# A change to a kernel

A Trainium2 kernel in raw Bass. Each change is traced through the code before it is run; then its result is given, and at the end why.

## The inputs

The reference program's inputs, by name, type and shape:

~~~text
x: float32 [8, 512, 512]
ctx_1024: float32 [8, 512, 512]
fside_1x16xSxS2_0: float32 [1, 16, 512, 512]
mask_Bx1xSxS2_ik1: int32 [8, 1, 512, 512]
L0_xattn_Wq: float32 [512, 512]
L0_xattn_bq: float32 [512]
L0_xattn_Wk: float32 [512, 512]
L0_xattn_bk: float32 [512]
L0_xattn_Wv: float32 [512, 512]
L0_xattn_bv: float32 [512]
L0_xattn_Wo: float32 [512, 512]
L0_xattn_bo: float32 [512]
L0_ffn_W1: float32 [2048, 512]
L0_ffn_W2: float32 [512, 2048]
L0_ffn_ln_g: float32 [512]
L0_ffn_ln_b: float32 [512]
L0_ffn_router_W: float32 [256, 512]
L0_ffn_router_b: float32 [256]
L0_ffn_raw_U: float32 [256, 512]
L0_ffn_raw_V: float32 [256, 512]
L0_ffn_gamma: float32 [1, 1, 512]
~~~

## The kernel

This version passes the check below. Parts that the changes do not touch are left out, as marked.

~~~python
from contextlib import ExitStack
import concourse.bass as bass
from concourse import mybir
P = 128
F32 = mybir.dt.float32
F32R = mybir.dt.float32r
I32 = mybir.dt.int32
ALU = mybir.AluOpType
ACT = mybir.ActivationFunctionType
AX_X = mybir.AxisListType.X
PASSES = ((0, 0), (0, 1), (1, 0))
B, S, D, H = 8, 512, 512, 16
DK = D // H
NT = S // P
NC = D // P
# ... lines 16 to 19 left out
NB = 256
NL = NB // P
LN_EPS = 1e-5
# ... lines 23 to 26 left out
def build(nc, x, ctxT, bias, mask, WqT, bq, WkT, bk, WvT, bv, WoT, bo, W1T, W2T,
          ln_g, ln_b, rWT, rb, rawU, rawV, gamma, out):
    qh_d, ql_d, kh_d, kl_d = (
        nc.dram_tensor(n, (NC * B, P, S), F32, kind="Internal").ap() for n in ("qh_d", "ql_d", "kh_d", "kl_d"))
    v_d = nc.dram_tensor("v_d", (NC * B, S, HG * VW), F32, kind="Internal").ap()
    pos_d = nc.dram_tensor("pos_d", (B, S, S), F32, kind="Internal").ap()
    att_d = nc.dram_tensor("att_d", (NC * B, S, P), F32, kind="Internal").ap()
    part_d = nc.dram_tensor("part_d", (B, S, D), F32, kind="Internal").ap()
    zh_d, zl_d = (nc.dram_tensor(n, (B, P, NC, S), F32, kind="Internal").ap() for n in ("zh_d", "zl_d"))
    with ExitStack() as top:
        ident = top.enter_context(nc.sbuf_tensor("ident", [P, P], F32))
        ones = top.enter_context(nc.sbuf_tensor("ones", [P, P], F32))
        neg_half = top.enter_context(nc.sbuf_tensor("neg_half", [P, NT], F32))
# ... lines 40 to 46 stand in the diff
    return ap.rearrange("(t p) n -> p t n", p=P)
def need(eng, semaphore, count):
    if not isinstance(count, int) or count > 0:
        eng.wait_ge(semaphore, count)
def gate(eng, passed):
    eng.sem_inc(passed, 1)
def behind(g, j, lag, steps, rounds):
    if j - lag >= 0:
        return None if isinstance(g, int) and g == rounds else (g, j - lag)
    return None if isinstance(g, int) and g == 0 else (g - 1, j - lag + steps)
def walk_rounds(eng, step, last, steps, rounds):
    for j in range(steps):
        step(0, j, True)
    with eng.Fori(1, rounds) as g:
        for j in range(steps):
            step(g, j, True)
    for j in range(last):
        step(rounds, j, False)
def project(nc, ident, ones, neg_half, x, ctxT, mask, WqT, bq, WkT, bk, WvT, bv,
            qh_d, ql_d, kh_d, kl_d, v_d, pos_d):
    NPJ = 3 * NC
    NPB = 4
    NTB = 3
    with ExitStack() as ctx:
        def sb(name, shape, dt=F32):
            return ctx.enter_context(nc.sbuf_tensor("p_" + name, shape, dt))
        def sem(name):
            return ctx.enter_context(nc.semaphore("p_" + name))
# ... lines 75 to 95 left out
        stats = sb("stats", [P, NT, 6])
        mv = sb("mv", [P, NT, 2])
        var_e = sb("var_e", [P, NT])
        rstd = sb("rstd", [P, NT])
        ps_t = ctx.enter_context(nc.psum_tensor("p_ps_t", [P, NTB, S], F32))
        ps_j = ctx.enter_context(nc.psum_tensor("p_ps_j", [P, NPB, D], F32))
        ps_f = ctx.enter_context(nc.psum_tensor("p_ps_f", [P, S], F32))
# ... lines 103 to 105 left out
        x_in, c_in, m_in = sem("x_in"), sem("c_in"), sem("m_in")
        raw_in = [x_in, c_in, m_in]
        w_high, w_low = sem("w_high"), sem("w_low")
        pos_done, min_done, fac_done, cols_done = sem("pos_done"), sem("min_done"), sem("fac_done"), sem("cols_done")
        stats_done, mv_done, var_done, rstd_done, xn_done = (
            sem("stats_done"), sem("mv_done"), sem("var_done"), sem("rstd_done"), sem("xn_done"))
# ... lines 112 to 120 left out
        passed = sem("passed")
# ... lines 122 to 132 left out
            def load(b, seen):
                sp.wait_ge(w_low, 3)
                if seen:
                    sp.wait_ge(xn_done, NT * b)
                    sp.wait_ge(x_in, 16 * b + 16)
                sp.dma_start(x_raw[:, :, :], tokens(x[b])).then_inc(x_in, 16)
                if seen:
                    sp.wait_ge(cT_low, b)
                sp.dma_start(c_raw[:, :, :], tokens(ctxT[b])).then_inc(c_in, 16)
                if seen:
                    sp.wait_ge(pos_done, b)
                sp.dma_start(m_raw[:, :, :], tokens(mask[b])).then_inc(m_in, 16)
            def store(b):
                sp.wait_ge(pos_done, b + 1)
                sp.dma_start(tokens(pos_d[b]), pos[:, :, :]).then_inc(pos_out, 16)
                sp.wait_ge(q_high, NC * (b + 1))
                sp.wait_ge(q_low, NC * (b + 1))
                for n, dst in ((0, qh_d), (1, ql_d)):
                    sp.dma_start(dst.rearrange("(c b) p n -> b p c n", c=NC)[b],
                                 qk[n][:, :, :].bitcast(F32)).then_inc(qk_out, 16)
                sp.wait_ge(bank_free, NPB + NPJ * b + 2 * NC)
                for n, dst in ((2, kh_d), (3, kl_d)):
                    sp.dma_start(dst.rearrange("(c b) p n -> b p c n", c=NC)[b],
                                 qk[n][:, :, :].bitcast(F32)).then_inc(qk_out, 16)
                sp.wait_ge(v_high, NT * (b + 1))
                sp.wait_ge(v_low, NT * (b + 1))
                for c in range(NC):
                    sp.dma_start(tokens(v_d[B * c + b]),
                                 v_s[:, :, c * HG * VW:(c + 1) * HG * VW].bitcast(F32)).then_inc(v_out, 16)
# ... lines 162 to 326 left out
def attend(nc, ident, bias, qh_d, ql_d, kh_d, kl_d, v_d, pos_d, att_d):
# ... lines 328 to 332 left out
    NE = 4
    NP = 4
# ... lines 335 to 337 left out
    with ExitStack() as ctx:
        def sb(name, shape, dt=F32):
            return ctx.enter_context(nc.sbuf_tensor("a_" + name, shape, dt))
        def sem(name):
            return ctx.enter_context(nc.semaphore("a_" + name))
# ... lines 343 to 357 left out
        ps_t = ctx.enter_context(nc.psum_tensor("a_ps_t", [P, 2, S], F32))
        ps_o = ctx.enter_context(nc.psum_tensor("a_ps_o", [P, 2, S], F32))
        ps_c = ctx.enter_context(nc.psum_tensor("a_ps_c", [P, NT, 2 * DK + 1], F32))
# ... lines 361 to 364 left out
        scored, summed, exped, turned, high, low, pv_done = (
            sem("scored"), sem("summed"), sem("exped"), sem("turned"), sem("high"), sem("low"), sem("pv_done"))
        o_copied, turned_back, inverted, y_done = sem("o_copied"), sem("turned_back"), sem("inverted"), sem("y_done")
        y_out = [sem("y_out0"), sem("y_out1")]
        passed = sem("passed")
# ... lines 370 to 372 left out
        def walk(eng, step, last):
            walk_rounds(eng, step, last, TR, ROUNDS)
# ... lines 375 to 377 left out
            def load(g, j):
                n = 2 * g + j
                for t, (q_d, k_d) in enumerate(((qh_d, kh_d), (qh_d, kl_d), (ql_d, kh_d), (ql_d, kl_d))):
                    rows = slice(DK * t, DK * (t + 1))
                    sp.dma_start(q4[rows, j, :, :].bitcast(F32), q_d[n].rearrange("(i p) n -> p i n", p=DK)) \
                        .then_inc(qkv_in[j], 16)
                    sp.dma_start(k4[rows, j, :, :].bitcast(F32), k_d[n].rearrange("(i p) n -> p i n", p=DK)) \
                        .then_inc(qkv_in[j], 16)
                sp.dma_start(v[:, j, :, :].bitcast(F32), tokens(v_d[n])).then_inc(qkv_in[j], 16)
            def load_pos(g, j):
                sp.dma_start(pos[:, j, :, :], tokens(pos_d[g % (B // 2) * 2 + j])).then_inc(pos_in[j], 16)
            def store(g, j):
                sp.wait_ge(y_done, UR * g + HG * (j + 1))
                sp.dma_start(tokens(att_d[2 * g + j]), y[:, j, :, :]).then_inc(y_out[j], 16)
# ... lines 392 to 443 left out
        def _(pe):
            def step(g, j, more):
# ... lines 446 to 471 left out
                if at := lagged(g, j, TURN):
# ... lines 473 to 475 left out
                    for kt in range(NT):
                        last = pe.transpose(ps_t[:, at[1] % 2, kt * P:(kt + 1) * P],
                                            pr[:, at[1] % NE, kt * P:(kt + 1) * P], ident[:, :])
                    last.then_inc(turned, 1)
            walk(pe, step, BACK)
        @block.vector
        def _(dve):
            dve.sem_inc(summed, NN)
            def step(g, j, more):
                if more:
# ... lines 486 to 490 left out
                    dve.tensor_tensor_reduce(sc[:, j % NE, :], ps_s[:, j % NS, :], nbm[:, j % NN, :], 1.0, 3.0e38,
                                             ALU.add, ALU.min, nmax[:, j % NE:j % NE + 1]).then_inc(summed, 1)
                if at := lagged(g, j, LOW):
                    n = TR * at[0] + at[1]
                    dve.wait_ge(high, n + 1)
                    dve.tensor_tensor(out=turned_tile(pT_l, at), in0=bank(at),
                                      in1=turned_tile(pT_h, at).bitcast(F32), op=ALU.subtract).then_inc(low, 1)
                if (at := lagged(g, j, NORM)) and at[1] % NT == NT - 1:
                    b, i, _, u = tile(at)
# ... lines 500 to 504 left out
                    dve.tensor_tensor(out=o_low[:, u % 2, :, :], in0=ps_c[:, :, 0:DK], in1=o_low[:, u % 2, :, :],
                                      op=ALU.add).then_inc(inverted, 1)
                    dve.wait_ge(inverted, 2 * n + 2)
                    dve.wait_ge(y_out[b], 16 * at[0] + 16)
                    dve.tensor_tensor(out=y[:, b, :, i * DK:(i + 1) * DK], in0=o_low[:, u % 2, :, :],
                                      in1=rsum[:, u % 2, :].rearrange("p (t o) -> p t o", o=1).broadcast_to([P, NT, DK]),
                                      op=ALU.mult).then_inc(y_done, 1)
            walk(dve, step, NORM)
        @block.scalar
        def _(act):
            def step(g, j, more):
                if more:
                    n = TR * g + j
                    act.wait_ge(summed, NN + n + 1)
                    need(act, turned, n - NE + 1)
                    act.activation(pr[:, j % NE, :], sc[:, j % NE, :], ACT.Exp, scale=-1.0,
                                   bias=nmax[:, j % NE:j % NE + 1]).then_inc(exped, 1)
                if at := lagged(g, j, HIGH):
                    n = TR * at[0] + at[1]
                    act.wait_ge(turned, n + 1)
                    if at[1] % NT == 0:
                        need(act, pv_done, n - (NP - 1) * NT)
                    act.activation(turned_tile(pT_h, at), bank(at), ACT.Copy).then_inc(high, 1)
                if (at := lagged(g, j, OUT)) and at[1] % NT == NT - 1:
                    u = at[1] // NT
                    n = UR * at[0] + u
                    act.wait_ge(pv_done, TR * at[0] + at[1] + 1)
# ... lines 532 to 657 stand in the diff
            dve.wait_ge(lat_max, 1)
# ... lines 659 to 726 stand in the diff
                gate(dve, passed)
                for t in range(NT):
                    dve.match_replace(sel[:, t, :], top[:, t, :], rc[:, t, :], -1.0e30).then_inc(rep_done, 1)
# ... lines 730 to 751 stand in the diff
                dve.wait_ge(den_done, b + 1)
                dve.reciprocal(coef[:, :], coef[:, :]).then_inc(dinv_done, 1)
                dve.wait_ge(dinv_done, b + 1)
# ... lines 755 to 843 stand in the diff
    STEPS = 2 * NF
    ROUNDS = B // 2
    with ExitStack() as ctx:
        def sb(name, shape, dt=F32):
            return ctx.enter_context(nc.sbuf_tensor("f_" + name, shape, dt))
        def sem(name):
            return ctx.enter_context(nc.semaphore("f_" + name))
        w1 = [sb("w1_h", [P, NC, FF], F32R), sb("w1_l", [P, NC, FF], F32R)]
        w2 = [sb("w2_h", [P, NF, D], F32R), sb("w2_l", [P, NF, D], F32R)]
        zT = [sb("zT_h", [P, 2, NC, S], F32R), sb("zT_l", [P, 2, NC, S], F32R)]
        part = sb("part", [P, NT, D])
        y = sb("y", [P, NT, D])
        g_f = sb("g_f", [P, NG, S])
        g_h, g_l = sb("g_h", [P, NG, S], F32R), sb("g_l", [P, NG, S], F32R)
        ps_h = ctx.enter_context(nc.psum_tensor("f_ps_h", [P, NG, S], F32))
        ps_y = ctx.enter_context(nc.psum_tensor("f_ps_y", [P, NT, D], F32))
        stage_in = [sem("stage_in0"), sem("stage_in1")]
        w_high, w_low = sem("w_high"), sem("w_low")
# ... lines 862 to 872 left out
        def placed(n, w):
            _, kind, m = pieces[n]
# ... lines 875 to 877 left out
        def _(sp):
            for n, (src, _, _) in enumerate(pieces):
                need(sp, w_low, n - 1)
                sp.dma_start(staged(n), src).then_inc(stage_in[n % 2], 16)
            sp.wait_ge(w_low, len(pieces))
            sp.sem_inc(y_out, 16)
            def load(g, j):
                for h, z_d in enumerate((zh_d, zl_d)):
                    sp.dma_start(zT[h][:, j, :, :].bitcast(F32), z_d[2 * g + j]).then_inc(z_in[j], 16)
            def load_part(b):
                sp.dma_start(part[:, :, :], tokens(part_d[b])).then_inc(part_in, 16)
            def store(b):
                sp.wait_ge(y_done, NT * (b + 1))
                sp.dma_start(tokens(out[b]), y[:, :, :]).then_inc(y_out, 16)
# ... lines 892 to 921 left out
        def _(dve):
            for n in range(len(pieces)):
# ... lines 924 to 926 left out
                dve.wait_ge(w_high, n + 1)
                dve.tensor_tensor(out=placed(n, kind[1]), in0=staged(n), in1=placed(n, kind[0]).bitcast(F32),
                                  op=ALU.subtract).then_inc(w_low, 1)
# ... lines 930 to 945 left out
        def _(pe):
            pe.wait_ge(w_low, len(pieces))
            def step(g, j, more):
                if more:
# ... lines 950 to 954 left out
                    passes = [(w1[x][:, k, fs], zT[y][:, b, k, :]) for k in range(NC) for x, y in PASSES]
                    for m, (w, a) in enumerate(passes):
                        last = pe.matmul(ps_h[:, j % NG, :], w, a, start=m == 0, stop=m == len(passes) - 1)
                    last.then_inc(hidden, 1)
                if at := behind(g, j, LAG, STEPS, ROUNDS):
# ... lines 960 to 962 left out
                    for t in range(NT):
                        if f == 0:
                            need(pe, y_done, NT * (b - 1) + t + 1)
                        gs = [a[:, at[1] % NG, t * P:(t + 1) * P] for a in (g_h, g_l)]
                        for m, (x, y) in enumerate(PASSES):
                            last = pe.matmul(ps_y[:, t, :], gs[x], w2[y][:, f, :],
                                             start=f == 0 and m == 0, stop=f == NF - 1 and m == 2)
                    last.then_inc(g_used, 1)
            walk_rounds(pe, step, LAG, STEPS, ROUNDS)
INPUTS = ("x", "ctxT", "bias", "mask", "WqT", "bq", "WkT", "bk", "WvT", "bv", "WoT", "bo", "W1T", "W2T",
          "ln_g", "ln_b", "rWT", "rb", "rawU", "rawV", "gamma")
def kernel(x, ctx_1024, fside_1x16xSxS2_0, mask_Bx1xSxS2_ik1, L0_xattn_Wq, L0_xattn_bq, L0_xattn_Wk, L0_xattn_bk,
           L0_xattn_Wv, L0_xattn_bv, L0_xattn_Wo, L0_xattn_bo, L0_ffn_W1, L0_ffn_W2, L0_ffn_ln_g, L0_ffn_ln_b,
           L0_ffn_router_W, L0_ffn_router_b, L0_ffn_raw_U, L0_ffn_raw_V, L0_ffn_gamma):
    import numpy as np
    import concourse.bacc as bacc
    from concourse.bass_utils import run_bass_kernel_spmd
    given = {
        "x": x, "ctxT": np.asarray(ctx_1024).transpose(0, 2, 1), "bias": fside_1x16xSxS2_0,
# ... lines 982 to 988 stand in the diff
    nc = bacc.Bacc("TRN2", target_bir_lowering=False, num_devices=1)
    arrays, aps = {}, []
    for name in INPUTS:
        a = np.ascontiguousarray(given[name])
        arrays["in_" + name] = a
        aps.append(nc.dram_tensor("in_" + name, a.shape, mybir.dt.from_np(a.dtype), kind="ExternalInput").ap())
    out = nc.dram_tensor("out_x", (B, S, D), F32, kind="ExternalOutput").ap()
    build(nc, *aps, out)
    result = run_bass_kernel_spmd(nc, [arrays], core_ids=[0])
    return result.results[0]["out_x"]
~~~

## The check

Each version is built for the chip and then run in the instruction-level simulator with its race detector on. The run must end, and the outputs must be finite and agree with the reference within bounds. A version can fail by a data race, a semaphore race, a deadlock, NaN or inf, wrong values, a read of memory that it has not written, or a refusal by the build. The simulator fills memory that was never written with NaN and refuses most reads of bytes that still belong to an earlier tile. The race detector takes semaphore waits and drains, with what follows from them, as order. Queue order serves between TensorE's matmuls and transposes, except in the row-tile case below; on another engine it does not order a compute instruction's write after an earlier compute instruction's read, whatever the distance. It also counts as data races, when nothing orders them, two engines on one PSUM bank and 32-partition quadrant, reads included; two matmuls from different row tiles of one tiling mode into one bank and quadrant; and two Pool instructions in which different Q7 cores both read or both write the same 16 partitions, the cores being counted from each operand's start partition. A wait on an engine's compute instruction covers its earlier compute instructions. Most reads of SBUF or PSUM bytes last written under another tensor's name are refused, padding included.

## Change 1, to the kernel above

~~~diff
--- before.py
+++ after.py
@@ -40,7 +40,7 @@
         project(nc, ident, ones, neg_half, x, ctxT, mask, WqT, bq, WkT, bk, WvT, bv,
                 qh_d, ql_d, kh_d, kl_d, v_d, pos_d)
         attend(nc, ident, bias, qh_d, ql_d, kh_d, kl_d, v_d, pos_d, att_d)
-        mix(nc, ident, neg_half, x, att_d, WoT, bo, ln_g, ln_b, rWT, rb, rawU, rawV, gamma,
+        mix(nc, ident, ones, neg_half, x, att_d, WoT, bo, ln_g, ln_b, rWT, rb, rawU, rawV, gamma,
             part_d, zh_d, zl_d)
         feed(nc, W1T, W2T, zh_d, zl_d, part_d, out)
 def tokens(ap):
@@ -532,126 +532,177 @@
                     need(act, turned_back, n - 1)
                     act.activation(o_sb[:, u % 2, :], ps_o[0:2 * DK + 1, u % 2, :], ACT.Copy).then_inc(o_copied, 1)
             walk(act, step, OUT)
-def mix(nc, ident, neg_half, x, att_d, WoT, bo, ln_g, ln_b, rWT, rb, rawU, rawV, gamma, part_d, zh_d, zl_d):
+def mix(nc, ident, ones, neg_half, x, att_d, WoT, bo, ln_g, ln_b, rWT, rb, rawU, rawV, gamma, part_d, zh_d, zl_d):
     with ExitStack() as ctx:
         def sb(name, shape, dt=F32):
             return ctx.enter_context(nc.sbuf_tensor("m_" + name, shape, dt))
         def sem(name):
             return ctx.enter_context(nc.semaphore("m_" + name))
         att = sb("att", [P, NT, D])
-        x_in_t = sb("x_in_t", [P, NT, D])
+        x_b = sb("x_b", [P, NT, D])
         aT = [sb("aT_h", [P, NC, S], F32R), sb("aT_l", [P, NC, S], F32R)]
         zT = [sb("zT_h", [P, NC, S], F32R), sb("zT_l", [P, NC, S], F32R)]
-        rT = [sb("rT_h", [P, NC, S], F32R), sb("rT_l", [P, NC, S], F32R)]
         hT = [sb("hT_h", [P, NL, S], F32R), sb("hT_l", [P, NL, S], F32R)]
-        x1 = sb("x1", [P, NT, D])
+        x1 = sb("x1", [P, 2, NT, D])
         z = sb("z", [P, NT, D])
-        rin = sb("rin", [P, NT, D])
         wo = [sb("wo_h", [P, NC, D], F32R), sb("wo_l", [P, NC, D], F32R)]
-        rw = [sb("rw_h", [P, NC, NB], F32R), sb("rw_l", [P, NC, NB], F32R)]
-        ut = [sb("ut_h", [P, NC, NB], F32R), sb("ut_l", [P, NC, NB], F32R)]
+        ru = [sb("ru_h", [P, NC, 2 * NB], F32R), sb("ru_l", [P, NC, 2 * NB], F32R)]
         vg = [sb("vg_h", [P, NL, D], F32R), sb("vg_l", [P, NL, D], F32R)]
-        bo_r, g_r, b_r, gam_r = sb("bo_r", [P, D]), sb("g_r", [P, D]), sb("b_r", [P, D]), sb("gam_r", [P, D])
-        rb_r = sb("rb_r", [P, NB])
-        rc, hl = sb("rc", [P, NT, NB]), sb("hl", [P, NT, NB])
+        bo_r, gam_r, rb_r, r_row = sb("bo_r", [P, D]), sb("gam_r", [P, D]), sb("rb_r", [P, NB]), sb("r_row", [P, NB])
+        g_c, b_c = sb("g_c", [P, NC]), sb("b_c", [P, NC])
+        b_cols = sb("b_cols", [P, NC, P])
+        g_mean = sb("g_mean", [P, NB])
+        rw_f = sb("rw_f", [P, NC, NB])
+        rc, hl, sel = sb("rc", [P, NT, NB]), sb("hl", [P, NT, NB]), sb("sel", [P, NT, NB])
+        r_abs, r_pos, u = sb("r_abs", [P, NT, NB]), sb("r_pos", [P, NT, NB]), sb("u", [P, NT, NB])
+        w, u_kept, ln_w = sb("w", [P, NT, NB]), sb("u_kept", [P, NT, NB]), sb("ln_w", [P, NT, NB])
         top = sb("top", [P, NT, 8])
-        sel = sb("sel", [P, NT, NB])
-        e_u, e_d = sb("e_u", [P, NT, NB]), sb("e_d", [P, NT, NB])
-        lnw = sb("lnw", [P, NT, NB])
         ssum, tanh_s, coef = sb("ssum", [P, NT]), sb("tanh_s", [P, NT]), sb("coef", [P, NT])
-        stats, mv = sb("stats", [P, 2, NT, 6]), sb("mv", [P, 2, NT, 2])
-        var_e, rstd = sb("var_e", [P, 2, NT]), sb("rstd", [P, 2, NT])
-        nrm = sb("nrm", [P, 2 * NL])
-        nrm_s = sb("nrm_s", [P, 2 * NL])
-        nrm_r = sb("nrm_r", [P, 2 * NL])
+        stats, mv = sb("stats", [P, NT, 6]), sb("mv", [P, NT, 2])
+        var_e, rstd, var_z, eps_t = sb("var_e", [P, NT]), sb("rstd", [P, NT]), sb("var_z", [P, NT]), sb("eps_t", [P, NT])
+        rs = sb("rs", [P, 2, NT])
+        nrm, nrm_s, nrm_r = sb("nrm", [P, 2 * NL]), sb("nrm_s", [P, 2 * NL]), sb("nrm_r", [P, 2 * NL])
         ps_t = ctx.enter_context(nc.psum_tensor("m_ps_t", [P, 2, S], F32))
-        ps_o = ctx.enter_context(nc.psum_tensor("m_ps_o", [P, 4, D], F32))
-        ps_r = ctx.enter_context(nc.psum_tensor("m_ps_r", [P, 2, 2, NB], F32))
-        rows_in, w_in = sem("rows_in"), sem("w_in")
-        lat_in, lat_sq, lat_root, lat_max, lat_inv, lat_unit, lat_gam, lat_turned = (
-            sem(n) for n in ("lat_in", "lat_sq", "lat_root", "lat_max", "lat_inv", "lat_unit", "lat_gam", "lat_turned"))
+        ps_o = ctx.enter_context(nc.psum_tensor("m_ps_o", [P, NT, D], F32))
+        ps_r = ctx.enter_context(nc.psum_tensor("m_ps_r", [P, 2, 2 * NB], F32))
+        rows_in, w_in, lat_in = sem("rows_in"), sem("w_in"), sem("lat_in")
+        lat_sq, lat_root, lat_max, lat_inv, lat_unit, lat_gam, lat_turned = (
+            sem(n) for n in ("lat_sq", "lat_root", "lat_max", "lat_inv", "lat_unit", "lat_gam", "lat_turned"))
+        g_scaled, g_summed, g_mean_done, g_centred = (
+            sem(n) for n in ("g_scaled", "g_summed", "g_mean_done", "g_centred"))
         w_high, w_low = sem("w_high"), sem("w_low")
-        att_in, x_in = sem("att_in"), sem("x_in")
+        att_in, x_in, xb_done = sem("att_in"), sem("x_in"), sem("xb_done")
         turned, t_high, t_low = sem("turned"), sem("t_high"), sem("t_low")
         o_ready, o_read = sem("o_ready"), sem("o_read")
-        x1_half, x1_done = sem("x1_half"), sem("x1_done")
-        stats_done, mv_done, var_done, rstd_done = (
-            sem("stats_done"), sem("mv_done"), sem("var_done"), sem("rstd_done"))
-        z_done, rz_done, rg_done, rin_done = sem("z_done"), sem("rz_done"), sem("rg_done"), sem("rin_done")
-        r_ready, rb_done, hl_done, clip_done, top_done = (
-            sem("r_ready"), sem("rb_done"), sem("hl_done"), sem("clip_done"), sem("top_done"))
-        rep_done, sel_done, abs_done, u_done, d_done, w_done, err_done, sp_done, al_done = (
-            sem(n) for n in ("rep_done", "sel_done", "abs_done", "u_done", "d_done", "w_done", "err_done",
-                             "sp_done", "al_done"))
+        stats_done, mv_done, var_done, rstd_done, vz_done, z_done = (
+            sem(n) for n in ("stats_done", "mv_done", "var_done", "rstd_done", "vz_done", "z_done"))
+        eps_made = sem("eps_made")
+        r_ready, r_read, hl_read = sem("r_ready"), sem("r_read"), sem("hl_read")
+        clip_done, top_done, rep_done, sel_done = (
+            sem(n) for n in ("clip_done", "top_done", "rep_done", "sel_done"))
+        abs_done, pos_done, u_done, w_done, kept_done, ln_done, err_done, rest_done, al_done = (
+            sem(n) for n in ("abs_done", "pos_done", "u_done", "w_done", "kept_done", "ln_done", "err_done",
+                             "rest_done", "al_done"))
         sum_done, tanh_done, den_done, dinv_done, coef_done, hz_done = (
             sem(n) for n in ("sum_done", "tanh_done", "den_done", "dinv_done", "coef_done", "hz_done"))
         z_out, part_out = sem("z_out"), sem("part_out")
         passed = sem("passed")
-        NTR = 3 * NC + NL
-        NO = 2 * NT
+        TURNS = 2 * NC + NL
+        SUMS = 2 * NT
+        def turns_of(b, last):
+            n = 2 * NC + TURNS * b
+            return (None, n, None) if last else (n, n + NC, n + NC + NL)
+        def sums_of(b, last):
+            n = NT + SUMS * b
+            return (None, n) if last else (n, n + NT)
+        def walk(eng, front, body):
+            front()
+            with eng.Fori(0, B // 2 - 1) as r:
+                for p in range(2):
+                    body(2 * r + p, p, False)
+            body(B - 2, 0, False)
+            body(B - 1, 1, True)
         block = ctx.enter_context(nc.Block())
         @block.sync
         def _(sp):
             def row(v, n):
                 return v.rearrange("(a n) -> a n", a=1).broadcast_to([P, n])
             sp.dma_start(att[:, :, :], tokens(WoT)).then_inc(w_in, 16)
-            sp.dma_start(x_in_t[:, 0:2, :].rearrange("p t (s n) -> p (t s) n", n=NB), tokens(rWT)).then_inc(w_in, 16)
+            sp.dma_start(rw_f[:, :, :], tokens(rWT)).then_inc(w_in, 16)
             sp.dma_start(z[:, 0:NL, :], tokens(rawU)).then_inc(lat_in, 16)
             sp.dma_start(z[:, NL:2 * NL, :], tokens(rawV)).then_inc(lat_in, 16)
-            for dst, v, n in ((bo_r, bo, D), (g_r, ln_g, D), (b_r, ln_b, D), (gam_r, gamma, D), (rb_r, rb, NB)):
+            for dst, v, n in ((bo_r, bo, D), (gam_r, gamma, D), (rb_r, rb, NB)):
                 sp.dma_start(dst[:, :], row(v, n)).then_inc(rows_in, 16)
-            sp.sem_inc(z_out, 32)
+            sp.dma_start(g_c[:, :], ln_g).then_inc(rows_in, 16)
+            sp.dma_start(b_c[:, :], ln_b).then_inc(rows_in, 16)
             sp.sem_inc(part_out, 16)
-            sp.wait_ge(w_low, 2)
-            def load(b):
+            def load_att(b):
                 for c in range(NC):
                     sp.dma_start(att[:, :, c * P:(c + 1) * P], tokens(att_d[B * c + b])).then_inc(att_in, 16)
-                sp.dma_start(x_in_t[:, :, :], tokens(x[b])).then_inc(x_in, 16)
-            def store(b):
-                sp.wait_ge(t_high, NTR * b + 2 * NC)
-                sp.wait_ge(t_low, NTR * b + 2 * NC)
+            def load_x(b):
+                sp.dma_start(x_b[:, :, :], tokens(x[b])).then_inc(x_in, 16)
+            def store_z(b, n):
+                sp.wait_ge(t_low, n + NC)
                 sp.dma_start(zh_d[b], zT[0][:, :, :].bitcast(F32)).then_inc(z_out, 16)
                 sp.dma_start(zl_d[b], zT[1][:, :, :].bitcast(F32)).then_inc(z_out, 16)
-                sp.wait_ge(o_read, 4 + NO * b + NO)
-                sp.dma_start(tokens(part_d[b]), x1[:, :, :]).then_inc(part_out, 16)
-            load(0)
-            with sp.Fori(0, B - 1) as b:
-                sp.wait_ge(turned, NTR * b + NC)
-                sp.wait_ge(x1_done, NT * b + NT)
-                load(b + 1)
-                store(b)
-            store(B - 1)
-            sp.wait_ge(z_out, 32 * (B + 1))
+            def front():
+                load_x(0)
+                sp.wait_ge(w_low, 1)
+                load_att(0)
+                sp.wait_ge(turned, NC)
+                load_att(1)
+                sp.wait_ge(o_read, NT)
+                load_x(1)
+                store_z(0, NC)
+            def body(b, p, last):
+                t_att, _, t_z = turns_of(b, last)
+                s_out, s_lat = sums_of(b, last)
+                if not last and not (isinstance(b, int) and b == B - 2):
+                    sp.wait_ge(turned, t_att + NC)
+                    load_att(b + 2)
+                    sp.wait_ge(o_read, s_out + NT)
+                    load_x(b + 2)
+                if not last:
+                    store_z(b + 1, t_z)
+                sp.wait_ge(o_read, s_lat + NT)
+                sp.dma_start(tokens(part_d[b]), x1[:, p, :, :]).then_inc(part_out, 16)
+            walk(sp, front, body)
+            sp.wait_ge(z_out, 32 * B)
             sp.wait_ge(part_out, 16 * (B + 1))
         @block.gpsimd
         def _(pool):
-            with pool.Fori(0, B) as b:
-                for n in range(2):
-                    pool.wait_ge(var_done, 2 * b + n + 1)
-                    pool.tensor_tensor(out=rstd[:, n, :], in0=var_e[:, n, :], in1=neg_half[:, :], op=ALU.pow) \
-                        .then_inc(rstd_done, 1)
-                for t in range(NT):
-                    pool.wait_ge(rz_done, NT * b + t + 1)
-                    pool.tensor_tensor(out=rin[:, t, :], in0=rin[:, t, :], in1=g_r[:, :], op=ALU.mult) \
-                        .then_inc(rg_done, 1)
-                    pool.wait_ge(rg_done, NT * b + t + 1)
-                    pool.tensor_tensor(out=rin[:, t, :], in0=rin[:, t, :], in1=b_r[:, :], op=ALU.add) \
-                        .then_inc(rin_done, 1)
+            pool.memset(eps_t[:, :], LN_EPS).then_inc(eps_made, 1)
+            pool.wait_ge(eps_made, 1)
+            pool.wait_ge(rows_in, 16 * 5)
+            def add_bo(b):
+                pool.wait_ge(x_in, 16 * b + 16)
+                for t in range(NT):
+                    pool.tensor_tensor(out=x_b[:, t, :], in0=x_b[:, t, :], in1=bo_r[:, :], op=ALU.add) \
+                        .then_inc(xb_done, 1)
+            def roots(b, p):
+                pool.wait_ge(var_done, b + 1)
+                pool.tensor_tensor(out=rstd[:, :], in0=var_e[:, :], in1=neg_half[:, :], op=ALU.pow) \
+                    .then_inc(rstd_done, 1)
+                pool.wait_ge(rstd_done, b + 1)
+                pool.tensor_tensor(out=var_z[:, :], in0=rstd[:, :], in1=rstd[:, :], op=ALU.mult).then_inc(vz_done, 1)
+                pool.wait_ge(vz_done, 4 * b + 1)
+                pool.tensor_tensor(out=var_z[:, :], in0=var_z[:, :], in1=mv[:, :, 1], op=ALU.mult).then_inc(vz_done, 1)
+                pool.wait_ge(vz_done, 4 * b + 2)
+                pool.tensor_tensor(out=var_z[:, :], in0=var_z[:, :], in1=eps_t[:, :], op=ALU.add).then_inc(vz_done, 1)
+                pool.wait_ge(vz_done, 4 * b + 3)
+                pool.tensor_tensor(out=rs[:, p, :], in0=var_z[:, :], in1=neg_half[:, :], op=ALU.pow) \
+                    .then_inc(vz_done, 1)
+            def front():
+                add_bo(0)
+                roots(0, 0)
+            def body(b, p, last):
+                if not last:
+                    add_bo(b + 1)
+                pool.wait_ge(kept_done, b + 1)
+                pool.tensor_tensor(out=w[:, :, :], in0=u[:, :, :], in1=u_kept[:, :, :], op=ALU.subtract) \
+                    .then_inc(err_done, 1)
+                pool.wait_ge(err_done, b + 1)
+                pool.tensor_tensor(out=w[:, :, :], in0=w[:, :, :], in1=r_pos[:, :, :], op=ALU.add) \
+                    .then_inc(rest_done, 1)
+                if not last:
+                    roots(b + 1, 1 - p)
+            walk(pool, front, body)
         @block.vector
         def _(dve):
-            dve.sem_inc(o_read, 4)
             def split(n, hi, lo, src):
-                dve.tensor_copy(hi[:, :, :], src).then_inc(w_high, 1)
+                dve.tensor_copy(hi, src).then_inc(w_high, 1)
                 dve.wait_ge(w_high, n + 1)
-                dve.tensor_tensor(out=lo[:, :, :], in0=src, in1=hi[:, :, :].bitcast(F32), op=ALU.subtract) \
-                    .then_inc(w_low, 1)
+                dve.tensor_tensor(out=lo, in0=src, in1=hi.bitcast(F32), op=ALU.subtract).then_inc(w_low, 1)
             dve.wait_ge(w_in, 32)
-            dve.wait_ge(rows_in, 80)
-            split(0, wo[0], wo[1], att[:, :, :])
-            split(1, rw[0], rw[1], x_in_t[:, 0:2, :].rearrange("p t (s n) -> p (t s) n", n=NB))
+            split(0, wo[0][:, :, :], wo[1][:, :, :], att[:, :, :])
+            dve.wait_ge(rows_in, 16 * 5)
+            for c in range(NC):
+                dve.tensor_scalar(b_cols[:, c, :], ones[:, :], b_c[:, c:c + 1], None, ALU.mult).then_inc(g_scaled, 1)
+            for c in range(NC):
+                dve.tensor_scalar(rc[:, c, :], rw_f[:, c, :], g_c[:, c:c + 1], None, ALU.mult).then_inc(g_scaled, 1)
             dve.wait_ge(lat_in, 32)
             for n in range(2 * NL):
-                dve.tensor_tensor_reduce(rin[:, n, :], z[:, n, :], z[:, n, :], 1.0, 0.0, ALU.mult, ALU.add,
+                dve.tensor_tensor_reduce(x1[:, 1, n, :], z[:, n, :], z[:, n, :], 1.0, 0.0, ALU.mult, ALU.add,
                                          nrm[:, n:n + 1]).then_inc(lat_sq, 1)
             dve.wait_ge(lat_root, 1)
             dve.tensor_scalar(nrm[:, :], nrm_s[:, :], UNIT_EPS, None, ALU.max).then_inc(lat_max, 1)
@@ -659,68 +710,65 @@
             dve.reciprocal(nrm_r[:, :], nrm[:, :]).then_inc(lat_inv, 1)
             dve.wait_ge(lat_inv, 1)
             for n in range(2 * NL):
-                dve.tensor_scalar(x1[:, n, :], z[:, n, :], nrm_r[:, n:n + 1], None, ALU.mult).then_inc(lat_unit, 1)
+                dve.tensor_scalar(x1[:, 0, n, :], z[:, n, :], nrm_r[:, n:n + 1], None, ALU.mult).then_inc(lat_unit, 1)
             dve.wait_ge(lat_unit, 2 * NL)
             for n in range(NL, 2 * NL):
-                dve.tensor_tensor(out=rin[:, n, :], in0=x1[:, n, :], in1=gam_r[:, :], op=ALU.mult) \
+                dve.tensor_tensor(out=x1[:, 1, n, :], in0=x1[:, 0, n, :], in1=gam_r[:, :], op=ALU.mult) \
                     .then_inc(lat_gam, 1)
             dve.wait_ge(lat_gam, NL)
-            split(2, vg[0], vg[1], rin[:, NL:2 * NL, :])
+            split(1, vg[0][:, :, :], vg[1][:, :, :], x1[:, 1, NL:2 * NL, :])
+            dve.wait_ge(g_summed, 2)
+            dve.tensor_scalar(g_mean[:, :], ps_r[:, 0, 0:NB], 1.0 / D, None, ALU.mult).then_inc(g_mean_done, 1)
+            dve.tensor_tensor(out=r_row[:, :], in0=ps_r[:, 1, 0:NB], in1=rb_r[:, :], op=ALU.add) \
+                .then_inc(g_mean_done, 1)
+            dve.wait_ge(g_mean_done, 2)
+            for c in range(NC):
+                dve.tensor_tensor(out=rc[:, c, :], in0=rc[:, c, :], in1=g_mean[:, :], op=ALU.subtract) \
+                    .then_inc(g_centred, 1)
+            dve.wait_ge(g_centred, NC)
+            split(2, ru[0][:, :, 0:NB], ru[1][:, :, 0:NB], rc[:, :, :])
             for h in range(2):
                 dve.wait_ge(lat_turned, h + 1)
-                src = ps_t[:, h, :].rearrange("p (c n) -> p c n", n=NB)
-                dve.tensor_copy(ut[0][:, 2 * h:2 * h + 2, :], src).then_inc(w_high, 1)
-                dve.wait_ge(w_high, 4 + h)
-                dve.tensor_tensor(out=ut[1][:, 2 * h:2 * h + 2, :], in0=src,
-                                  in1=ut[0][:, 2 * h:2 * h + 2, :].bitcast(F32), op=ALU.subtract).then_inc(w_low, 1)
-            def low(b, k, dst, c):
-                dve.wait_ge(t_high, NTR * b + k + 1)
-                dve.tensor_tensor(out=dst[1][:, c, :], in0=ps_t[:, k % 2, :], in1=dst[0][:, c, :].bitcast(F32),
-                                  op=ALU.subtract).then_inc(t_low, 1)
-            with dve.Fori(0, B) as b:
-                for c in range(NC):
-                    low(b, c, aT, c)
-                dve.wait_ge(x_in, 16 * b + 16)
-                dve.wait_ge(part_out, 16 * b + 16)
-                for t in range(NT):
-                    dve.wait_ge(o_ready, NO * b + t + 1)
-                    dve.tensor_tensor(out=x1[:, t, :], in0=ps_o[:, t, :], in1=bo_r[:, :], op=ALU.add) \
+                split(3 + h, ru[0][:, 2 * h:2 * h + 2, NB:2 * NB], ru[1][:, 2 * h:2 * h + 2, NB:2 * NB],
+                      ps_t[:, h, :].rearrange("p (c n) -> p c n", n=NB))
+            dve.sem_inc(r_read, 2)
+            def lows(n, dst, count):
+                for c in range(count):
+                    dve.wait_ge(t_high, n + c + 1)
+                    dve.tensor_tensor(out=dst[1][:, c, :], in0=ps_t[:, c % 2, :], in1=dst[0][:, c, :].bitcast(F32),
+                                      op=ALU.subtract).then_inc(t_low, 1)
+            def residual(b, p, n):
+                need(dve, part_out, 16 * b)
+                for t in range(NT):
+                    dve.wait_ge(xb_done, NT * b + t + 1)
+                    dve.wait_ge(o_ready, n + t + 1)
+                    dve.tensor_tensor(out=x1[:, p, t, :], in0=ps_o[:, t, :], in1=x_b[:, t, :], op=ALU.add) \
                         .then_inc(o_read, 1)
-                dve.wait_ge(o_read, 4 + NO * b + NT)
-                for t in range(NT):
-                    dve.tensor_tensor(out=x1[:, t, :], in0=x1[:, t, :], in1=x_in_t[:, t, :], op=ALU.add) \
-                        .then_inc(x1_done, 1)
-                def norm(n, src, dst, done):
-                    for t in range(NT):
-                        dve.bn_stats(stats[:, n, t, :], src[:, t, :]).then_inc(stats_done, 1)
-                    dve.wait_ge(stats_done, 2 * NT * b + (n + 1) * NT)
-                    gate(dve, passed)
-                    for t in range(NT):
-                        dve.bn_aggr(mv[:, n, t, :], stats[:, n, t, :]).then_inc(mv_done, 1)
-                    dve.wait_ge(mv_done, 2 * NT * b + (n + 1) * NT)
-                    dve.tensor_scalar(var_e[:, n, :], mv[:, n, :, 1], LN_EPS, None, ALU.add).then_inc(var_done, 1)
-                    dve.wait_ge(rstd_done, 2 * b + n + 1)
-                    for t in range(NT):
-                        dve.tensor_scalar(dst[:, t, :], src[:, t, :], mv[:, n, t, 0:1], rstd[:, n, t:t + 1],
-                                          ALU.subtract, ALU.mult).then_inc(done, 1)
-                dve.wait_ge(x1_done, NT * (b + 1))
-                norm(0, x1, z, z_done)
-                dve.wait_ge(z_done, NT * (b + 1))
-                norm(1, z, rin, rz_done)
-                for c in range(NC):
-                    low(b, NC + c, zT, c)
-                for c in range(NC):
-                    low(b, 2 * NC + c, rT, c)
+                for t in range(NT):
+                    dve.wait_ge(o_read, n + t + 1)
+                    dve.bn_stats(stats[:, t, :], x1[:, p, t, :]).then_inc(stats_done, 1)
+                need(dve, vz_done, 4 * b)
+                dve.wait_ge(stats_done, NT * (b + 1))
+                gate(dve, passed)
+                for t in range(NT):
+                    dve.bn_aggr(mv[:, t, :], stats[:, t, :]).then_inc(mv_done, 1)
+                dve.wait_ge(mv_done, NT * (b + 1))
+                dve.tensor_scalar(var_e[:, :], mv[:, :, 1], LN_EPS, None, ALU.add).then_inc(var_done, 1)
+            def normalise(b, p):
+                dve.wait_ge(rstd_done, b + 1)
+                for t in range(NT):
+                    dve.tensor_scalar(z[:, t, :], x1[:, p, t, :], mv[:, t, 0:1], rstd[:, t:t + 1],
+                                      ALU.subtract, ALU.mult).then_inc(z_done, 1)
+            def route(b, p):
+                dve.wait_ge(vz_done, 4 * b + 4)
                 for t in range(NT):
                     dve.wait_ge(r_ready, NT * b + t + 1)
-                    dve.tensor_tensor(out=rc[:, t, :], in0=ps_r[:, t % 2, 0, :], in1=rb_r[:, :], op=ALU.add) \
-                        .then_inc(rb_done, 1)
-                    dve.tensor_copy(hl[:, t, :], ps_r[:, t % 2, 1, :]).then_inc(hl_done, 1)
-                dve.wait_ge(rb_done, NT * (b + 1))
+                    dve.scalar_tensor_tensor(out=rc[:, t, :], in0=ps_r[:, t % 2, 0:NB], scalar=rs[:, p, t:t + 1],
+                                             in1=r_row[:, :], op0=ALU.mult, op1=ALU.add).then_inc(r_read, 1)
+                dve.wait_ge(r_read, 2 + NT * (b + 1))
                 dve.tensor_scalar(rc[:, :, :], rc[:, :, :], -TAU, TAU, ALU.max, ALU.min).then_inc(clip_done, 1)
                 dve.wait_ge(clip_done, b + 1)
-                dve.scalar_tensor_tensor(out=e_d[:, :, :], in0=rc[:, :, :], scalar=-1.0, in1=rc[:, :, :],
-                                         op0=ALU.mult, op1=ALU.max).then_inc(abs_done, 1)
+                gate(dve, passed)
                 for t in range(NT):
                     dve.max(top[:, t, :], rc[:, t, :]).then_inc(top_done, 1)
                 dve.wait_ge(top_done, NT * (b + 1))
@@ -730,22 +778,15 @@
                 dve.wait_ge(rep_done, NT * (b + 1))
                 dve.tensor_tensor(out=sel[:, :, :], in0=sel[:, :, :], in1=rc[:, :, :], op=ALU.not_equal) \
                     .then_inc(sel_done, 1)
-                dve.wait_ge(u_done, b + 1)
-                dve.tensor_scalar(e_d[:, :, :], e_u[:, :, :], 1.0, 1.0, ALU.add, ALU.subtract).then_inc(d_done, 1)
-                dve.wait_ge(d_done, b + 1)
-                dve.wait_ge(w_done, b + 1)
-                dve.tensor_tensor(out=e_u[:, :, :], in0=e_u[:, :, :], in1=e_d[:, :, :], op=ALU.subtract) \
-                    .then_inc(err_done, 1)
-                dve.wait_ge(err_done, b + 1)
-                dve.scalar_tensor_tensor(out=e_u[:, :, :], in0=rc[:, :, :], scalar=0.0, in1=e_u[:, :, :],
-                                         op0=ALU.max, op1=ALU.add).then_inc(sp_done, 1)
-                dve.wait_ge(sp_done, b + 1)
-                dve.tensor_tensor(out=e_u[:, :, :], in0=e_u[:, :, :], in1=lnw[:, :, :], op=ALU.add) \
-                    .then_inc(al_done, 1)
+            def weigh(b):
+                dve.wait_ge(rest_done, b + 1)
+                dve.wait_ge(ln_done, b + 1)
+                dve.tensor_tensor(out=w[:, :, :], in0=w[:, :, :], in1=ln_w[:, :, :], op=ALU.add).then_inc(al_done, 1)
                 dve.wait_ge(al_done, b + 1)
                 dve.wait_ge(sel_done, b + 1)
-                for t in range(NT):
-                    dve.tensor_tensor_reduce(sel[:, t, :], e_u[:, t, :], sel[:, t, :], 1.0, 0.0, ALU.mult, ALU.add,
+                gate(dve, passed)
+                for t in range(NT):
+                    dve.tensor_tensor_reduce(sel[:, t, :], w[:, t, :], sel[:, t, :], 1.0, 0.0, ALU.mult, ALU.add,
                                              ssum[:, t:t + 1]).then_inc(sum_done, 1)
                 dve.wait_ge(sum_done, NT * (b + 1))
                 dve.tensor_scalar(coef[:, :], ssum[:, :], UNIT_EPS, None, ALU.add).then_inc(den_done, 1)
@@ -755,89 +796,135 @@
                 dve.wait_ge(tanh_done, b + 1)
                 dve.tensor_tensor(out=coef[:, :], in0=coef[:, :], in1=tanh_s[:, :], op=ALU.mult).then_inc(coef_done, 1)
                 dve.wait_ge(coef_done, b + 1)
-                dve.wait_ge(hl_done, NT * (b + 1))
+                dve.wait_ge(hl_read, 2 + NT * (b + 1))
                 for t in range(NT):
                     dve.scalar_tensor_tensor(out=hl[:, t, :], in0=sel[:, t, :], scalar=coef[:, t:t + 1],
                                              in1=hl[:, t, :], op0=ALU.mult, op1=ALU.mult).then_inc(hz_done, 1)
-                for c in range(NL):
-                    low(b, 3 * NC + c, hT, c)
-                for t in range(NT):
-                    dve.wait_ge(o_ready, NO * b + NT + t + 1)
-                    dve.tensor_tensor(out=x1[:, t, :], in0=ps_o[:, t, :], in1=x1[:, t, :], op=ALU.add) \
+            def front():
+                lows(0, aT, NC)
+                residual(0, 0, 0)
+                normalise(0, 0)
+                lows(NC, zT, NC)
+            def body(b, p, last):
+                t_att, t_lat, t_z = turns_of(b, last)
+                s_out, s_lat = sums_of(b, last)
+                if not last:
+                    lows(t_att, aT, NC)
+                route(b, p)
+                if not last:
+                    residual(b + 1, 1 - p, s_out)
+                weigh(b)
+                if not last:
+                    normalise(b + 1, 1 - p)
+                lows(t_lat, hT, NL)
+                if not last:
+                    lows(t_z, zT, NC)
+                for t in range(NT):
+                    dve.wait_ge(o_ready, s_lat + t + 1)
+                    dve.tensor_tensor(out=x1[:, p, t, :], in0=ps_o[:, t, :], in1=x1[:, p, t, :], op=ALU.add) \
                         .then_inc(o_read, 1)
+            walk(dve, front, body)
         @block.scalar
         def _(act):
             act.wait_ge(lat_sq, 2 * NL)
             act.activation(nrm_s[:, :], nrm[:, :], ACT.Sqrt).then_inc(lat_root, 1)
-            def high(b, k, dst, c):
-                act.wait_ge(turned, NTR * b + k + 1)
-                act.activation(dst[0][:, c, :], ps_t[:, k % 2, :], ACT.Copy).then_inc(t_high, 1)
-            with act.Fori(0, B) as b:
-                for c in range(NC):
-                    high(b, c, aT, c)
-                act.wait_ge(z_out, 32 * b + 32)
-                for c in range(NC):
-                    high(b, NC + c, zT, c)
-                for c in range(NC):
-                    high(b, 2 * NC + c, rT, c)
+            act.sem_inc(hl_read, 2)
+            def highs(n, dst, count):
+                for c in range(count):
+                    act.wait_ge(turned, n + c + 1)
+                    act.activation(dst[0][:, c, :], ps_t[:, c % 2, :], ACT.Copy).then_inc(t_high, 1)
+            def front():
+                act.wait_ge(w_low, 5)
+                highs(0, aT, NC)
+                highs(NC, zT, NC)
+            def body(b, p, last):
+                t_att, t_lat, t_z = turns_of(b, last)
+                if not last:
+                    highs(t_att, aT, NC)
+                for t in range(NT):
+                    act.wait_ge(r_ready, NT * b + t + 1)
+                    act.activation(hl[:, t, :], ps_r[:, t % 2, NB:2 * NB], ACT.Copy).then_inc(hl_read, 1)
+                act.wait_ge(clip_done, b + 1)
+                act.activation(r_abs[:, :, :], rc[:, :, :], ACT.Abs).then_inc(abs_done, 1)
+                act.activation(r_pos[:, :, :], rc[:, :, :], ACT.Relu).then_inc(pos_done, 1)
                 act.wait_ge(abs_done, b + 1)
-                act.activation(e_u[:, :, :], e_d[:, :, :], ACT.Exp, scale=-1.0).then_inc(u_done, 1)
+                act.activation(u[:, :, :], r_abs[:, :, :], ACT.Exp, scale=-1.0).then_inc(u_done, 1)
                 act.wait_ge(u_done, b + 1)
-                act.activation(lnw[:, :, :], e_u[:, :, :], ACT.Ln, bias=1.0).then_inc(w_done, 1)
+                act.activation(w[:, :, :], u[:, :, :], ACT.Identity, bias=1.0).then_inc(w_done, 1)
+                act.wait_ge(w_done, b + 1)
+                act.activation(u_kept[:, :, :], w[:, :, :], ACT.Identity, bias=-1.0).then_inc(kept_done, 1)
+                act.activation(ln_w[:, :, :], u[:, :, :], ACT.Ln, bias=1.0).then_inc(ln_done, 1)
                 act.wait_ge(sum_done, NT * (b + 1))
                 act.activation(tanh_s[:, :], ssum[:, :], ACT.Tanh).then_inc(tanh_done, 1)
-                for c in range(NL):
-                    high(b, 3 * NC + c, hT, c)
+                highs(t_lat, hT, NL)
+                if not last:
+                    act.wait_ge(z_out, 32 * (b + 1))
+                    highs(t_z, zT, NC)
+            walk(act, front, body)
         @block.tensor
         def _(pe):
+            pe.wait_ge(g_scaled, 2 * NC)
+            for c in range(NC):
+                last = pe.matmul(ps_r[:, 0, 0:NB], ones[:, :], rc[:, c, :], start=c == 0, stop=c == NC - 1)
+            last.then_inc(g_summed, 1)
+            for c in range(NC):
+                last = pe.matmul(ps_r[:, 1, 0:NB], b_cols[:, c, :], rw_f[:, c, :], start=c == 0, stop=c == NC - 1)
+            last.then_inc(g_summed, 1)
             pe.wait_ge(lat_unit, 2 * NL)
             for c in range(NC):
                 for n in range(NL):
                     last = pe.transpose(ps_t[:, c // 2, (c % 2 * NL + n) * P:(c % 2 * NL + n + 1) * P],
-                                        x1[:, n, c * P:(c + 1) * P], ident[:, :])
+                                        x1[:, 0, n, c * P:(c + 1) * P], ident[:, :])
                 if c % 2:
                     last.then_inc(lat_turned, 1)
             pe.wait_ge(w_low, 5)
-            def turn(b, k, src, c):
-                if k >= 2:
-                    pe.wait_ge(t_low, NTR * b + k - 1)
-                for t in range(NT):
-                    last = pe.transpose(ps_t[:, k % 2, t * P:(t + 1) * P], src[:, t, c * P:(c + 1) * P], ident[:, :])
-                last.then_inc(turned, 1)
-            def sums(dst, a, w, n):
-                passes = [(a[x_][:, k, :], w[y_][:, k, :]) for k in range(n) for x_, y_ in ((0, 0), (0, 1), (1, 0))]
-                for m, (s_, t_) in enumerate(passes):
-                    last = pe.matmul(dst, s_, t_, start=m == 0, stop=m == len(passes) - 1)
+            def turn(n, src, count):
+                for c in range(count):
+                    need(pe, t_low, n + c - 1)
+                    for t in range(NT):
+                        last = pe.transpose(ps_t[:, c % 2, t * P:(t + 1) * P], src[:, t, c * P:(c + 1) * P],
+                                            ident[:, :])
+                    last.then_inc(turned, 1)
+            def sums(dst, a, w_, t, chunks):
+                passes = [(a[m][:, k, t * P:(t + 1) * P], w_[n][:, k, :]) for k in range(chunks) for m, n in PASSES]
+                for n, (stationary, moving) in enumerate(passes):
+                    last = pe.matmul(dst, stationary, moving, start=n == 0, stop=n == len(passes) - 1)
                 return last
-            def of_tile(pair, t):
-                return [a[:, :, t * P:(t + 1) * P] for a in pair]
-            with pe.Fori(0, B) as b:
-                pe.wait_ge(att_in, 16 * NC * (b + 1))
-                for c in range(NC):
-                    turn(b, c, att, c)
-                pe.wait_ge(t_low, NTR * b + NC)
-                for t in range(NT):
-                    pe.wait_ge(o_read, NO * b + t + 1)
-                    sums(ps_o[:, t, :], of_tile(aT, t), wo, NC).then_inc(o_ready, 1)
-                pe.wait_ge(z_done, NT * (b + 1))
-                for c in range(NC):
-                    turn(b, NC + c, z, c)
-                pe.wait_ge(rin_done, NT * (b + 1))
-                for c in range(NC):
-                    turn(b, 2 * NC + c, rin, c)
-                pe.wait_ge(t_low, NTR * b + 3 * NC)
-                for t in range(NT):
-                    if t >= 2:
-                        pe.wait_ge(hl_done, NT * b + t - 1)
-                    sums(ps_r[:, t % 2, 0, :], of_tile(rT, t), rw, NC)
-                    sums(ps_r[:, t % 2, 1, :], of_tile(zT, t), ut, NC).then_inc(r_ready, 1)
+            def project_out(n):
+                for t in range(NT):
+                    need(pe, o_read, n + t - NT + 1)
+                    sums(ps_o[:, t, :], aT, wo, t, NC).then_inc(o_ready, 1)
+            def front():
+                pe.wait_ge(att_in, 16 * NC)
+                turn(0, att, NC)
+                pe.wait_ge(t_low, NC)
+                project_out(0)
+                pe.wait_ge(z_done, NT)
+                turn(NC, z, NC)
+            def body(b, p, last):
+                t_att, t_lat, t_z = turns_of(b, last)
+                s_out, s_lat = sums_of(b, last)
+                if not last:
+                    pe.wait_ge(att_in, 16 * NC * (b + 2))
+                    turn(t_att, att, NC)
+                pe.wait_ge(t_low, 2 * NC + TURNS * b)
+                for t in range(NT):
+                    pe.wait_ge(r_read, NT * b + t + 1)
+                    pe.wait_ge(hl_read, NT * b + t + 1)
+                    sums(ps_r[:, t % 2, :], zT, ru, t, NC).then_inc(r_ready, 1)
+                if not last:
+                    pe.wait_ge(t_low, t_att + NC)
+                    project_out(s_out)
                 pe.wait_ge(hz_done, NT * (b + 1))
-                for c in range(NL):
-                    turn(b, 3 * NC + c, hl, c)
-                pe.wait_ge(t_low, NTR * b + NTR)
-                for t in range(NT):
-                    pe.wait_ge(o_read, NO * b + NT + t + 1)
-                    sums(ps_o[:, t, :], of_tile(hT, t), vg, NL).then_inc(o_ready, 1)
+                turn(t_lat, hl, NL)
+                if not last:
+                    pe.wait_ge(z_done, NT * (b + 2))
+                    turn(t_z, z, NC)
+                pe.wait_ge(t_low, t_lat + NL)
+                for t in range(NT):
+                    pe.wait_ge(o_read, s_lat + t - NT + 1)
+                    sums(ps_o[:, t, :], hT, vg, t, NL).then_inc(o_ready, 1)
+            walk(pe, front, body)
 def feed(nc, W1T, W2T, zh_d, zl_d, part_d, out):
     LAG = 2
     NG = 4
@@ -982,7 +1069,8 @@
         "mask": np.asarray(mask_Bx1xSxS2_ik1)[:, 0],
         "WqT": np.asarray(L0_xattn_Wq).T, "bq": np.asarray(L0_xattn_bq).reshape(NC, P).T, "WkT": np.asarray(L0_xattn_Wk).T, "bk": np.asarray(L0_xattn_bk).reshape(NC, P).T,
         "WvT": np.asarray(L0_xattn_Wv).T, "bv": L0_xattn_bv, "WoT": np.asarray(L0_xattn_Wo).T, "bo": L0_xattn_bo,
-        "W1T": np.asarray(L0_ffn_W1).T, "W2T": np.asarray(L0_ffn_W2).T, "ln_g": L0_ffn_ln_g, "ln_b": L0_ffn_ln_b,
+        "W1T": np.asarray(L0_ffn_W1).T, "W2T": np.asarray(L0_ffn_W2).T, "ln_g": np.asarray(L0_ffn_ln_g).reshape(NC, P).T,
+        "ln_b": np.asarray(L0_ffn_ln_b).reshape(NC, P).T,
         "rWT": np.asarray(L0_ffn_router_W).T, "rb": L0_ffn_router_b, "rawU": L0_ffn_raw_U, "rawV": L0_ffn_raw_V,
         "gamma": np.asarray(L0_ffn_gamma).reshape(-1),
     }
~~~

### Trace

1. The diff in order.
- `build`: passes `ones` to `mix`.
- Buffers: `x1` gains a two-slot axis; `rT` and `rin` go; `ru` [P, NC, 512] joins router and U weights; `r_abs`, `r_pos`, `u`, `w`, `u_kept`, `ln_w` are new.
- PSUM: `ps_r` becomes [P, 2, 2*NB]; `ps_t` [P, 2, 512] and `ps_o` [P, 4, 512] keep their sizes.
- `walk`, `turns_of`, `sums_of`: front, then bodies b = 0..7, numbering `turned`/`t_low` and `o_ready`/`o_read`.
- SP: `load_att`, `load_x`, `store_z` and the part store, on `z_out` and `part_out`.
- Pool: `add_bo`, `roots`, the softplus residue.
- DVE: gain folding, `residual`, `normalise`, `route`, `weigh`, the final add.
- ACT: evacuates the U half of `ps_r` into `hl`; softplus pieces.
- PE: folded-gain sums, one 512-wide matmul group into `ps_r`.
- Host: `ln_g`, `ln_b` become [P, NC].

2. Numbering of turns. TURNS = 2*4 + 2 = 10. The front uses 0..3 (aT) and 4..7 (zT). Body 0: n = 8, so aT 8..11, hT 12..13, zT 14..17. Body 3: n = 38, 42, 44. Body 7: n = 78, only hT 78..79. PE, ACT and DVE walk these in the same order. `need(pe, t_low, n + c - 1)` before turn n+c frees bank c%2 last used by turn n+c-2; every start is even, so parity holds. Counts agree.

3. Numbering of sums. The front uses 0..3; body b has `s_out` = 4+8b and `s_lat` = 8+8b; body 7 has `s_lat` = 60, total 64. `need(pe, o_read, n + t - NT + 1)` at n = 4, t = 0 asks 1, which is the read of sum 0 in the same bank. DVE increments in order: `residual(b + 1)`, then the final add. This closes.

4. Could the setup read unwritten bytes or stall? `g_scaled` reaches 8 before PE reads `rc` and `b_cols`; `w_in` at 32 covers `rw_f`, `rows_in` at 80 covers five DMAs including `g_c` and `b_c`. `split` indices 0,1,2,3,4 give `w_low` 5, which PE and ACT await. The lat transposes write `ps_t` after `lat_unit` 4, and DVE reads them after `lat_turned`. `ps_r` banks 0 and 1 are read only after `g_summed` 2. Bytes are written before being read, and no cycle appears.

5. Is `x1[:, 1 - p]` overwritten under a store? `need(dve, part_out, 16 * b)` called for b+1: in body 0 it asks 16, the initial `sem_inc`; in body 3 (batch 4) it asks 64, the initial 16 plus stores 0..2, so slot 0's batch 2 has left; in body 6 (batch 7) 112, stores 0..5. The old weight use of slot 1 by `split(1, ...)` is covered, since DVE's `o_ready` wait follows PE's `w_low` 5. Slot 0's lat transposes are covered by `lat_turned`. This closes.

6. Are zT, aT, hT rewritten while in use? `highs(t_z, ...)` waits `turned`, whose turn follows the `ps_r` sums on PE, and `z_out` 32*(b+1), exactly all stores issued by then. The low halves follow `t_high`. aT and hT are covered by the same PE position. `z` in `normalise(b + 1)` follows `lows(t_z, ...)` of the previous trip, which needed that turn. Nothing open.

7. The softplus chain. ACT writes `w`, then `u_kept` after `w_done`; Pool overwrites `w` after `kept_done`; DVE adds `ln_w` after `rest_done` and `ln_done`. ACT's next-trip write of `w` follows its `sum_done` wait. `rc` is rewritten by DVE after `rest_done`, hence after `kept_done`, which stands behind ACT's Abs and Relu. Pool's `rstd` for the next batch waits `var_done`, a later DVE instruction than the `normalise` that read it. All ordered, and no Pool operand is in PSUM.

8. Who reads `ps_r`, and when? PE fills a whole bank: `sums(ps_r[:, t % 2, :], zT, ru, t, NC).then_inc(r_ready, 1)`, 512 fp32 = 2048 bytes, one bank per slot. Router logits lie in columns 0..255, U products in columns 256..511 of that same bank, on all 128 partitions.
DVE: `dve.wait_ge(r_ready, NT * b + t + 1)`, then reads `in0=ps_r[:, t % 2, 0:NB]`, `.then_inc(r_read, 1)`.
ACT: `act.wait_ge(r_ready, NT * b + t + 1)`, then `act.activation(hl[:, t, :], ps_r[:, t % 2, NB:2 * NB], ACT.Copy).then_inc(hl_read, 1)`.
The removed code had DVE read both halves, so only one reader touched the bank.

9. Does anything order the two readers? Take b = 0, t = 0: both wait for `r_ready` 1. DVE has waited on `vz_done` 4 first; ACT has finished `highs(8, aT, 4)`. ACT waits on no `r_read` here, and DVE waits on no `hl_read` until `weigh`, after the loop. DVE's earlier `lows(t_att, ...)` waits cover ACT's aT copies, not the hl copy. ACT's next wait on a semaphore that DVE itself raises is `clip_done` 1, after its four copies. So neither read comes before the other by any semaphore. At t = 2, PE waits `r_read` 3 and `hl_read` 3 (each seeded with 2), ordering PE's write after both reads of t = 0, but again not one read against the other. The case repeats at t = 3, in a middle trip b = 3 (r_ready 13..16), and at b = 7 (29..32).

10. Do disjoint columns save it? The Trainium skill's page "PSUM — Partial Sum Buffer" states that ScalarE and VectorE accessing one bank and quadrant together collide, reads against reads included, even on disjoint columns, with wrong data and an error. The check counts this pair as a data race too. A following question is whether ACT and DVE also meet at `ps_t`: there DVE waits `t_high` first, so that pair is ordered. The `ps_r` pair remains open.

11. Remaining progress. SP loads batch b+2 only after `turned` t_att+4 and `o_read` s_out+4; PE needs batch b+1 `att_in`, loaded one trip earlier; the front issues batches 0 and 1. Pool's `roots(b + 1, ...)` follows `rest_done`, and DVE's `normalise(b + 1)` comes after `weigh(b)`. No engine waits on one that stands behind it. Values: `rs` scales centred router sums, `r_row` adds the bias row, consistent with two normalisations folded.

12. Weighing. The count checks, buffer reuse and progress close. The ACT and DVE reads of one `ps_r` bank in `route` are unordered on every trip, starting at the first `r_ready`. No earlier failure was found, so the forecast is a PSUM bank conflict, reported as a data race.

Verdict before the run: it fails with a data race (chance of passing: 4 in 100).

### Result

The version failed with a data race.

~~~text
PsumBankConflict: PSUM bank conflict (core 0): Activation READ(m_ps_r) and the earlier DVE READ(m_ps_r) both use PSUM bank 6, partitions 0-31, and nothing orders them: the earlier instruction is DVE instruction #2422 and engine Activation is only synchronized with DVE instructions through #2419.
Prior Instruction I-4313 : DVE TensorScalarPtr wait:S[m_r_ready]>=R[DVE_tmp_4310] out=[dt.float32@m_rc_set:[[1024, 128], [1, 256]]] in=[dt.float32@m_ps_r_set:[[1024, 128], [1, 256]], dt.float32@m_rs_set:[[8, 128], [1, 1]], dt.float32@m_r_row_set:[[256, 128], [1, 256]]] op0=AluOpType.mult reverse0=False op1=AluOpType.add reverse1=False apply_transpose=False is_tensor_scalar_addr=False is_scalar_tensor_tensor=True is_tensor_tensor_scan=False negate_second_output=False  update:S[m_r_read]++1
Current Instruction I-4856 : ACT Activation wait:S[m_r_ready]>=R[Activation_tmp_4853] out=[dt.float32@m_hl_set:[[1024, 128], [1, 256]]] in=[dt.float32@m_ps_r_set+256:[[1024, 128], [1, 256]], 0, 1, 0] func=ActivationFunctionType.Copy  update:S[m_hl_read]++1
~~~

## Trying a fix

Step 9 found this fault: DVE instruction #2422 in `route` and ACT's `hl` copy both read `m_ps_r`, bank 6, behind `r_ready` alone, while Activation knows DVE only through #2419. A repair can order the two reads; `r_read`, seeded with 2, already counts DVE's.

~~~diff
--- before.py
+++ after.py
@@ -843,5 +843,5 @@
                     highs(t_att, aT, NC)
                 for t in range(NT):
-                    act.wait_ge(r_ready, NT * b + t + 1)
+                    act.wait_ge(r_read, 2 + NT * b + t + 1)
                     act.activation(hl[:, t, :], ps_r[:, t % 2, NB:2 * NB], ACT.Copy).then_inc(hl_read, 1)
                 act.wait_ge(clip_done, b + 1)
~~~

ACT now copies tile t only after DVE's read of it, count 2 + 4b + t + 1; that read itself followed `r_ready`, so PE's sums stay covered. DVE's next read of the bank follows PE's `hl_read` wait. `route` waits on no copy by ACT directly; through `r_ready` and PE's `hl_read` wait it stands behind ACT's copy of two tiles before, which waits on DVE's earlier read of that same tile, so no cycle appears: DVE needs only `vz_done` and `r_ready`. The remaining risk is a later fault that the first stop hid, in the rewritten softplus or the folded normalisation; the printed orders and counts there close. Chance of passing: 85 in 100.

The patched version passed the check.

The run confirms that ordering the two reads removes the conflict and that no later fault stops this check; it says nothing of a chip, where the version was not run. The patch cures the fault. It gives up the overlap of both engines' reads of one tile, and also the freedom of ACT to copy a tile before DVE has read it: through `r_read`, ACT's copies now stand behind DVE's `vz_done` wait as well. The forecast's "DVE needs only `vz_done` and `r_ready`" is too narrow: `route` also waits on DVE's own `r_read`, `clip_done`, `top_done` and `rep_done`, which close no cycle.

## Why change 1 failed

Two engines may not use one PSUM bank and quadrant at the same time, reads and disjoint columns included, as the check and the Trainium skill's "PSUM — Partial Sum Buffer" state. Before the change DVE alone read both halves, the second by `dve.tensor_copy(hl[:, t, :], ps_r[:, t % 2, 1, :])`. A chip would be harmed when the reads overlap: that page reports wrong read data and `PSUM_COLLISION`. Not run on one here.

The trace in hindsight. Steps 8 to 10 decided it, and they hold. Recounted values agree, among them `r_read` 3 and `hl_read` 3 at t = 2 of b = 0, and `r_ready` 29..32 at b = 7. The patched version, with one wait of ACT altered, passed, so for this check the doubts closed in steps 2 to 7 and 11 on numbering, buffer reuse and progress stay closed. Step 4's claim that bytes are written before being read also takes in `ones` and `ident`, whose filling is not in the printed lines; the passing run bears it out for the check.

To carry over. When a change packs two results into the same quadrants of one PSUM bank and gives them to ScalarE and VectorE, check that a semaphore orders the two reads against each other; a common wait on the TensorE producer does not.
